# Seeding the score banks with the attention mask: a ScalarE copy into PSUM replaces the per-bank mask matmul, with new semaphores and a reordered tile body

A Trainium2 kernel in raw Bass, reviewed for correctness before it was run.

## The reference

~~~python
import numpy as np
import jax
import jax.numpy as jnp
def _softmax(x, axis=-1):
    return jax.nn.softmax(x, axis=axis)
def _gelu(x):
    return jax.nn.gelu(x, approximate=True)
def _silu(x):
    return jax.nn.silu(x)
def _sigmoid(x):
    return jax.nn.sigmoid(x)
def _layernorm(x, axis=-1, eps=1e-05):
    m = jnp.mean(x, axis=axis, keepdims=True)
    v = jnp.var(x, axis=axis, keepdims=True)
    return (x - m) / jnp.sqrt(v + eps)
def _scatter_add(tgt, idx, src, axis=0):
    return tgt.at[idx].add(src)
def _segment_sum(src, seg, n):
    return jax.ops.segment_sum(src, seg, n)
kernel_name = 'mk_adaln_d1_jaxref_r8_5782fc'
def setup_inputs(seed: int=0):
    np.random.seed(seed)
    _w = jnp.asarray
    def _L0_attn_setup():
        import jax, jax.numpy as jnp
        import numpy as np
        EMBED_DIM = 256
        NUM_HEADS = 16
        HEAD_DIM = EMBED_DIM // NUM_HEADS
        WINDOW = 64
        CHUNK = WINDOW
        SCALE = 1.0 / float(np.sqrt(HEAD_DIM))
        def _sliding_window_attention(q, k, v):
            B, H, S, D = q.shape
            C = CHUNK
            nc = S // C
            qc = q.reshape(B, H, nc, C, D)
            kp = jnp.pad(k, ((0, 0), (0, 0), (C, 0), (0, 0))).reshape(B, H, nc + 1, C, D)
            vp = jnp.pad(v, ((0, 0), (0, 0), (C, 0), (0, 0))).reshape(B, H, nc + 1, C, D)
            kc = jnp.concatenate([kp[:, :, :-1], kp[:, :, 1:]], axis=-2)
            vc = jnp.concatenate([vp[:, :, :-1], vp[:, :, 1:]], axis=-2)
            qa = jnp.arange(C)
            ka = jnp.arange(2 * C)
            diff = C + qa[:, None] - ka[None, :]
            base = (diff >= 0) & (diff <= WINDOW)
            kv_pos = (jnp.arange(nc)[:, None] - 1) * C + ka[None, :]
            mask = base[None, :, :] & (kv_pos >= 0)[:, None, :]
            scores = jnp.einsum('bhncd,bhnkd->bhnck', qc, kc) * SCALE
            scores = jnp.where(mask[None, None], scores, -jnp.inf)
            attn = jax.nn.softmax(scores, axis=-1)
            out = jnp.einsum('bhnck,bhnkd->bhncd', attn, vc)
            return out.reshape(B, H, S, D)
        key = jax.random.key(seed)
        k1, k2, k3 = jax.random.split(key, 3)
        B, S, E = (2, 512, EMBED_DIM)
        x = jax.random.normal(k1, (B, S, E), dtype=jnp.float32)
        w_qkv = jax.random.normal(k2, (3 * E, E), dtype=jnp.float32) * (1.0 / np.sqrt(E))
        w_out = jax.random.normal(k3, (E, E), dtype=jnp.float32) * (1.0 / np.sqrt(E))
        return {'x': x, 'w_qkv': w_qkv, 'w_out': w_out}
    _L0_attn_in = _L0_attn_setup()
    def _L0_ffn_setup():
        import jax, jax.numpy as jnp
        import numpy as np
        from jax import lax
        H = 256
        I = 176
        E = 16
        K = 4
        ISH = 2 * I
        B, S = (4, 256)
        def _router(xf, rg_w, ru_w, extra_scale, extra_bias):
            g = xf @ rg_w.T
            u = xf @ ru_w.T
            scores = jnp.abs(u * jax.nn.silu(g))
            probs = jax.nn.softmax(scores.astype(jnp.float32), axis=-1)
            biased = probs + extra_bias[None, :]
            _, idx = lax.top_k(biased, K)
            orig = 1.0 + probs * extra_scale[None, :]
            w = jnp.take_along_axis(orig, idx, axis=1).astype(xf.dtype)
            return (w, idx)
        key = jax.random.key(seed)
        ks = jax.random.split(key, 12)
        sc = 0.02
        return {'x': jax.random.normal(ks[0], (B, S, H), dtype=jnp.float32), 'rg_w': jax.random.normal(ks[1], (E, H), dtype=jnp.float32) * sc, 'ru_w': jax.random.normal(ks[2], (E, H), dtype=jnp.float32) * sc, 'extra_scale': jnp.zeros((E,), dtype=jnp.float32), 'extra_bias': jnp.zeros((E,), dtype=jnp.float32), 'Wg': jax.random.normal(ks[3], (E, I, H), dtype=jnp.float32) * sc, 'Wu': jax.random.normal(ks[4], (E, I, H), dtype=jnp.float32) * sc, 'Wd': jax.random.normal(ks[5], (E, H, I), dtype=jnp.float32) * sc, 'Sg': jax.random.normal(ks[6], (ISH, H), dtype=jnp.float32) * sc, 'Su': jax.random.normal(ks[7], (ISH, H), dtype=jnp.float32) * sc, 'Sd': jax.random.normal(ks[8], (H, ISH), dtype=jnp.float32) * sc}
    _L0_ffn_in = _L0_ffn_setup()
    _L0_c = _w((lambda *s: np.random.randn(*s).astype(np.float32) * 0.05)(1, 256))
    _L0_wmod = _w((lambda *s: np.random.randn(*s).astype(np.float32) * 0.05)(256, 6 * 256) * 256 ** (-0.5))
    _d = {'L0_attn_x': _L0_attn_in['x'], 'L0_attn_w_qkv': _L0_attn_in['w_qkv'], 'L0_attn_w_out': _L0_attn_in['w_out'], 'L0_ffn_rg_w': _L0_ffn_in['rg_w'], 'L0_ffn_ru_w': _L0_ffn_in['ru_w'], 'L0_ffn_extra_scale': _L0_ffn_in['extra_scale'], 'L0_ffn_extra_bias': _L0_ffn_in['extra_bias'], 'L0_ffn_Wg': _L0_ffn_in['Wg'], 'L0_ffn_Wu': _L0_ffn_in['Wu'], 'L0_ffn_Wd': _L0_ffn_in['Wd'], 'L0_ffn_Sg': _L0_ffn_in['Sg'], 'L0_ffn_Su': _L0_ffn_in['Su'], 'L0_ffn_Sd': _L0_ffn_in['Sd'], 'L0_c': _L0_c, 'L0_wmod': _L0_wmod}
    _x0 = _d['L0_attn_x']
    _d['L0_attn_x'] = jax.random.normal(jax.random.fold_in(jax.random.key(seed), 1), (1, 2048, 256), dtype=_x0.dtype)
    del _x0
    return _d
def reference(L0_attn_x, L0_attn_w_qkv, L0_attn_w_out, L0_ffn_rg_w, L0_ffn_ru_w, L0_ffn_extra_scale, L0_ffn_extra_bias, L0_ffn_Wg, L0_ffn_Wu, L0_ffn_Wd, L0_ffn_Sg, L0_ffn_Su, L0_ffn_Sd, L0_c, L0_wmod):
    def _L0_attn_ref(x, w_qkv, w_out):
        import jax, jax.numpy as jnp
        import numpy as np
        EMBED_DIM = 256
        NUM_HEADS = 16
        HEAD_DIM = EMBED_DIM // NUM_HEADS
        WINDOW = 64
        CHUNK = WINDOW
        SCALE = 1.0 / float(np.sqrt(HEAD_DIM))
        def _sliding_window_attention(q, k, v):
            B, H, S, D = q.shape
            C = CHUNK
            nc = S // C
            qc = q.reshape(B, H, nc, C, D)
            kp = jnp.pad(k, ((0, 0), (0, 0), (C, 0), (0, 0))).reshape(B, H, nc + 1, C, D)
            vp = jnp.pad(v, ((0, 0), (0, 0), (C, 0), (0, 0))).reshape(B, H, nc + 1, C, D)
            kc = jnp.concatenate([kp[:, :, :-1], kp[:, :, 1:]], axis=-2)
            vc = jnp.concatenate([vp[:, :, :-1], vp[:, :, 1:]], axis=-2)
            qa = jnp.arange(C)
            ka = jnp.arange(2 * C)
            diff = C + qa[:, None] - ka[None, :]
            base = (diff >= 0) & (diff <= WINDOW)
            kv_pos = (jnp.arange(nc)[:, None] - 1) * C + ka[None, :]
            mask = base[None, :, :] & (kv_pos >= 0)[:, None, :]
            scores = jnp.einsum('bhncd,bhnkd->bhnck', qc, kc) * SCALE
            scores = jnp.where(mask[None, None], scores, -jnp.inf)
            attn = jax.nn.softmax(scores, axis=-1)
            out = jnp.einsum('bhnck,bhnkd->bhncd', attn, vc)
            return out.reshape(B, H, S, D)
        B, S, E = x.shape
        H, D = (NUM_HEADS, HEAD_DIM)
        qkv = x @ w_qkv.T
        qkv = qkv.reshape(B, S, 3, H, D).transpose(2, 0, 3, 1, 4)
        q, k, v = (qkv[0], qkv[1], qkv[2])
        o = _sliding_window_attention(q, k, v)
        o = o.transpose(0, 2, 1, 3).reshape(B, S, E)
        return o @ w_out.T
    def _L0_ffn_ref(x, rg_w, ru_w, extra_scale, extra_bias, Wg, Wu, Wd, Sg, Su, Sd):
        import jax, jax.numpy as jnp
        import numpy as np
        from jax import lax
        H = 256
        I = 176
        E = 16
        K = 4
        ISH = 2 * I
        B, S = (4, 256)
        def _router(xf, rg_w, ru_w, extra_scale, extra_bias):
            g = xf @ rg_w.T
            u = xf @ ru_w.T
            scores = jnp.abs(u * jax.nn.silu(g))
            probs = jax.nn.softmax(scores.astype(jnp.float32), axis=-1)
            biased = probs + extra_bias[None, :]
            _, idx = lax.top_k(biased, K)
            orig = 1.0 + probs * extra_scale[None, :]
            w = jnp.take_along_axis(orig, idx, axis=1).astype(xf.dtype)
            return (w, idx)
        shape = x.shape
        xf = x.reshape(-1, H)
        w, idx = _router(xf, rg_w, ru_w, extra_scale, extra_bias)
        coeff = jnp.einsum('tk,tke->te', w, jax.nn.one_hot(idx, E, dtype=w.dtype))
        def step(y, ew):
            wg, wu, wd, c = ew
            h = jax.nn.silu(xf @ wg.T) * (xf @ wu.T)
            return (y + h @ wd.T * c[:, None], None)
        y0 = jnp.zeros_like(xf)
        y, _ = lax.scan(step, y0, (Wg, Wu, Wd, coeff.T))
        z = jax.nn.silu(xf @ Sg.T) * (xf @ Su.T) @ Sd.T
        return (y + z).reshape(shape)
    x = L0_attn_x
    mod = (_silu(L0_c) @ L0_wmod).reshape(L0_c.shape[0], 6, 1, -1)
    sa, ca, ga, sb, cb, gb = (mod[:, 0], mod[:, 1], mod[:, 2], mod[:, 3], mod[:, 4], mod[:, 5])
    ga = (2 * (ga >= 0) - 1) * jnp.maximum(jnp.abs(ga), 0.25)
    gb = (2 * (gb >= 0) - 1) * jnp.maximum(jnp.abs(gb), 0.25)
    h = _layernorm(x, axis=-1) * (1 + ca) + sa
    x = x + ga * _L0_attn_ref(h, L0_attn_w_qkv, L0_attn_w_out)
    h = _layernorm(x, axis=-1) * (1 + cb) + sb
    x = x + gb * _L0_ffn_ref(h, L0_ffn_rg_w, L0_ffn_ru_w, L0_ffn_extra_scale, L0_ffn_extra_bias, L0_ffn_Wg, L0_ffn_Wu, L0_ffn_Wd, L0_ffn_Sg, L0_ffn_Su, L0_ffn_Sd)
    return x
_drawn_inputs = setup_inputs
def setup_inputs(seed=0):
    import zlib
    import numpy as np
    out = dict(_drawn_inputs(seed))
    spreads = {'L0_ffn_extra_scale': (0.0, 0.8), 'L0_ffn_extra_bias': (0.0, 0.8)}
    factors = {'L0_ffn_rg_w': 8.0,
     'L0_ffn_ru_w': 8.0,
     'L0_ffn_Wg': 8.0,
     'L0_ffn_Wu': 8.0,
     'L0_ffn_Wd': 8.0,
     'L0_ffn_Sg': 8.0,
     'L0_ffn_Su': 8.0,
     'L0_ffn_Sd': 8.0}
    for name, (base, spread) in spreads.items():
        noise = np.random.default_rng([zlib.crc32(name.encode()), seed]).standard_normal(out[name].shape)
        drawn = base * np.exp(spread * noise) if base else spread * noise
        out[name] = jnp.asarray(drawn.astype(out[name].dtype))
    for name, factor in factors.items():
        out[name] = (out[name] * factor).astype(out[name].dtype)
    return out
~~~

## The kernel before

This version passed the check below.

Parts that the change does not touch are left out, as marked.

~~~python
from contextlib import ExitStack
import concourse.bass as bass
from concourse import mybir
P = 128
S_LEN, D = 2048, 256
HEADS, DH = 16, 16
CH = 64
KD = D // P
TILES = S_LEN // P
GROUPS = TILES // 2
NE, TOPK, FI = 16, 4, 176
FH = FI // 2
SH_I = 2 * FI
EPS = 1e-5
SCALE = 1.0 / DH ** 0.5
BIG = 2.0 ** 100
HALF = 2 * DH
VALID = 3 * HALF
MASKS = 2 * (CH - 1)
WIN = 3 * CH
CAP = S_LEN + P
STEPS = (S_LEN * TOPK + NE * (P - 1)) // P
ONE_V = 2 * DH
VC = ONE_V + 1
WIDE = 3
UNROLL = 24
STEPS_RUN = 8 + -(-(STEPS - 8) // UNROLL) * UNROLL
FIRST = NE // 2
W_GU, W_DN = KD * 2 * FI, 2 * D
TB_PAD, TB_COL = 2, 20
L1_OPS, L2_OPS = 16, 16
R_OPS, P_OPS, RP_OPS = 20, 4, 9
W_EXP = W_GU + W_DN
HW = D + 2 * NE
IDS = D + NE
AHEAD, BY_V = 14, 6
PLACES = TOPK * S_LEN
LD = 3 * 16
# ... lines 39 to 42 left out
ALU = mybir.AluOpType
ACT = mybir.ActivationFunctionType
AX = mybir.AxisListType
# ... lines 46 to 108 left out
def project_qkv(nc, A, T, ctx, own):
    def sb(name, shape, dt=F32):
        return ctx.enter_context(nc.sbuf_tensor(name, shape, dt))
    def pb(name, shape):
        return ctx.enter_context(nc.psum_tensor(name, shape, F32))
    def sem(name):
        return own.enter_context(nc.semaphore(name))
# ... lines 116 to 151 left out
    TH = [pb(f"TH{i}", [P, 512]) for i in range(2)]
    QB = [pb(f"QB{i}", [P, 512]) for i in range(4)]
    VB = [pb(f"VB{i}", [P, 512]) for i in range(2)]
# ... lines 155 to 217 left out
    def _(eng):
# ... lines 219 to 245 left out
        eng.wait_ge(w_ld, 64)
        eng.activation(w_hl[:, :, 0, :], w_raw[:, :, 0:3 * D], ACT.Copy).then_inc(w_hi, 1)
        h_hi(-1, 1, (1,))
        h_hi(0, 0, (0, 1))
        normalise_x(1, 1)
        def group(g, u, i):
            for j, ev in enumerate((q_ev, q_ev, k_ev, k_ev)):
                if j == 0 and runs(g, 1):
                    eng.wait_ge(qk_st, 32 * g)
                eng.wait_ge(qk_mm, 4 * g + j + 1)
                eng.activation(ev[:, 0, j % 2, :], QB[j][:, 0:ev.shape[3]], ACT.Copy).then_inc(qk_hi, 1)
            if runs(g, 0, GROUPS - 3):
                normalise_x(g + 2, u)
            if runs(g, 0, GROUPS - 2):
                h_hi(g + 1, 1 - u, (0, 1))
            for j in range(2):
                eng.wait_ge(v_mm, 2 * g + j + 1)
                plain(eng)
                eng.activation(VW[:, bass.ds(HEADS * (2 * g + j), HEADS), 0:2 * DH].rearrange("p h (w d) -> p w h d", w=2),
                               VB[j][:, :].rearrange("p (w h d) -> p w h d", w=2, h=HEADS), ACT.Copy).then_inc(v_ev, 1)
            if isinstance(g, int) and g == GROUPS - 3:
                eng.wait_ge(wo_dve, KD)
                eng.activation(wo_hl[:, :, 0, :], w_raw[:, :, 3 * D:4 * D], ACT.Copy).then_inc(wo_hi, 1)
        for_groups(eng, group)
    @block.gpsimd
    def _(eng):
# ... lines 272 to 277 left out
        def modulate(g):
            eng.wait_ge(ln1_act, 2 * g + 4)
            if runs(g, 0):
                eng.wait_ge(h1_ready, g + 1)
            eng.tensor_tensor(h_t[:, :, :], xn[:, :, :], mod[:, 1:2, :].broadcast_to([P, 2, D]), ALU.mult).then_inc(ln1_mod, 1)
            eng.wait_ge(ln1_mod, g + 2)
            if runs(g, 0):
                eng.wait_ge(th1_mm, g + 1)
            eng.tensor_tensor(h[:, :, :], h_t[:, :, :], mod[:, 0:1, :].broadcast_to([P, 2, D]), ALU.add).then_inc(h1_ready, 1)
        def carry_on(g, par):
            eng.wait_ge(hT_lo, 2 * g + 1)
# ... lines 289 to 293 left out
            last = b[:, :, 2 * CH:3 * CH]
            eng.tensor_scalar(a[:, :, 0:CH], last.bitcast(F32), 1.0, None, ALU.mult).then_inc(carry, 1)
        eng.wait_ge(mod_cp, 2)
        modulate(-1)
# ... lines 298 to 307 left out
    def _(eng):
# ... lines 309 to 312 left out
        eng.wait_ge(c_exp, 1)
        ch.mark(eng.tensor_scalar(c_tmp[:, 1, :], c_tmp[:, 0, :], 1.0, None, ALU.add)).wait()
        ch.mark(eng.reciprocal(c_tmp[:, 2, :], c_tmp[:, 1, :])).wait()
        ch.mark(eng.tensor_tensor(c_tmp[:, 3, :], c_in[:, :], c_tmp[:, 2, :], ALU.mult)).wait()
        for k in range(KD):
            eng.tensor_scalar(c_col[:, k, :], ones_f[:, :], c_tmp[:, 3, k:k + 1], None, ALU.mult).then_inc(c_col_done, 1)
        def stats(g, par, count):
            ch = Chain(eng, ln1_dve, L1_OPS * (g + 1))
# ... lines 321 to 325 left out
            for j in range(2):
                ch.mark(eng.bn_stats(ln_st[:, j, :], x_in[:, par, j, :]))
            ch.wait(True)
            for j in range(2):
                ch.mark(eng.bn_aggr(ln_mv[:, j, :], ln_st[:, j, :]))
# ... lines 331 to 341 left out
        eng.wait_ge(mod_mm, 1)
        eng.tensor_scalar(mod[:, 0, :], QB[0][:, 0:D], 1.0, None, ALU.mult).then_inc(mod_cp, 1)
        eng.tensor_scalar(mod[:, 1, :], QB[0][:, D:2 * D], 1.0, None, ALU.add).then_inc(mod_cp, 1)
        eng.wait_ge(w_hi, 1)
        eng.tensor_tensor(w_hl[:, :, 1, :], w_raw[:, :, 0:3 * D], f(w_hl[:, :, 0, :]), ALU.subtract).then_inc(w_lo, 1)
# ... lines 347 to 349 left out
        eng.wait_ge(mod_mm, 3)
        eng.tensor_scalar(mod[:, 2, :], VB[0][:, D:2 * D], 1.0, None, ALU.mult).then_inc(mod_cp, 1)
        eng.tensor_scalar(mod[:, 3, :], VB[1][:, 0:D], 1.0, None, ALU.add).then_inc(mod_cp, 1)
        for i, raw in enumerate((VB[0][:, 0:D], VB[1][:, D:2 * D])):
            ch = Chain(eng, gate_dve, 5 * i)
# ... lines 355 to 361 left out
        def constants_and_out_weights():
# ... lines 363 to 365 left out
            eng.wait_ge(k_ld, 80)
            eng.tensor_copy(mask_key[:, :], mk_raw[:, 0, :]).then_inc(cst, 1)
            eng.tensor_copy(mask_qry[:, :], mk_raw[0:MASKS, 1, :]).then_inc(cst, 1)
            eng.tensor_copy(tri[:, :, :], tri_raw[:, :, :]).then_inc(cst, 1)
            for i in range(2):
                eng.tensor_copy(MM[i][0:MASKS, :].rearrange("p (h x) -> p h x", h=HEADS),
                                mk_raw[0:MASKS, 1:2, :].broadcast_to([MASKS, HEADS, P])).then_inc(cst, 1)
            eng.memset(VW[:, 0:TILES * HEADS, ONE_V:VC], 1.0).then_inc(cst, 1)
            eng.memset(VW[:, TILES * HEADS:, :], 0.0).then_inc(cst, 1)
# ... lines 375 to 394 left out
    def _(eng):
        def modulation(b, bank):
            for k in range(KD):
                mm = eng.matmul(bank[:, :], c_col[:, k, :], wmod[:, k, 2 * D * b:2 * D * (b + 1)], start=(k == 0),
# ... lines 399 to 442 left out
                win = slice(CH * j, CH * (j + 2))
                for c in range(2):
                    mm = three(eng, VB[j][:, c * D:(c + 1) * D],
                               [(hT[:, u, k, 0, c, win], hT[:, u, k, 1, c, win], w_hl[:, k, 0, 2 * D:3 * D], w_hl[:, k, 1, 2 * D:3 * D])
                                for k in range(KD)])
                mm.then_inc(v_mm, 1)
        for_groups(eng, group)
def attention_and_routing(nc, A, T, ctx, own):
    def sb(name, shape, dt=F32):
        return ctx.enter_context(nc.sbuf_tensor(name, shape, dt))
    def pb(name, shape):
        return ctx.enter_context(nc.psum_tensor(name, shape, F32))
    def sem(name):
        return own.enter_context(nc.semaphore(name))
    def sems(name, n):
        return [sem(f"{name}{i}") for i in range(n)]
    ident, iota_e, mod, VW, QC, K2, MM = [T[x] for x in ("ident", "iota_e", "mod", "VW", "QC", "K2", "MM")]
    mask_key, mask_qry, tri, r_hl, esc, wo_hl = [T[x] for x in ("mask_key", "mask_qry", "tri", "r_hl", "esc", "wo_hl")]
    half = T["half"]
    Q2 = [sb(f"Q2_{i}", [VALID + 1, HEADS, 2, CH], F32R) for i in range(4)]
    x_res = sb("x_res", [P, 4, D])
    x1 = T["x1"]
    ln_st = sb("ln2_st", [P, 2, 6])
    ln_mv = sb("ln2_mv", [P, 2, 2])
    ln_nw = sb("ln2_nw", [P, 4, 2])
    ln_rs = sb("ln2_rs", [P, 2])
    ln_nm = sb("ln2_nm", [P, 2])
    neg_m = sb("neg_m", [P, 2, HEADS])
    mT = sb("mT", [HEADS, 2, P], F32R)
    prob = sb("prob", [P, 4, 4 * P])
    rden = sb("rden", [P, 2, 8])
    o_n = sb("o_n", [P, D])
    oT = sb("oT", [P, 2, KD, P], F32R)
    xn2 = sb("xn2", [P, 2, D])
    h2t = sb("h2t", [P, 2, D])
    h2T = sb("h2T", [P, 2, 2, KD, P], F32R)
    rt = sb("rt", [P, 10, 2, NE])
    rw = sb("rw", [P, 2, 2, NE])
    r_sm = sb("r_sm", [P, 3, 2])
    pl = sb("pl", [P, 3, 2, NE])
    top8 = sb("top8", [P, 2, 8])
    top8i = sb("top8i", [P, 2, 8], U32)
    pk = sb("pk", [P, 2, 2, 2 * TOPK])
    onehot = sb("onehot", [P, 2, 2, TOPK, NE])
    ohs = sb("ohs", [P, 2, TOPK, NE])
    rank_f = sb("rank_f", [P, 2, NE])
    mask_e = sb("mask_e", [P, 2, 2, NE], F32R)
    msum = sb("msum", [P, 2, 2, NE], F32R)
    tab = sb("tab", [P, 8, NE])
    tab2 = sb("tab2", [P, 2, NE, NE])
    col = sb("col", [P, 8])
    entry_c = sb("entry_c", [P, 2])
    h2, slot_u, disp = T["h2"], T["slot_u"], T["disp"]
    count, steps_c, pad_i, step_i = T["count"], T["steps_c"], T["pad_i"], T["step_i"]
    X, Y = pb("X", [P, 512]), pb("Y", [P, 512])
    SB = [pb(f"SB{i}", [P, 512]) for i in range(2)]
    TB = [pb(f"TB{i}", [P, 512]) for i in range(2)]
    O = pb("O", [P, 2, 512])
    first, xres_ld = sem("first"), sems("xres_ld", 4)
    q_ld, keys_ld, q_spread, kv_zero = sem("q_ld"), sems("keys_ld", 2), sem("q_spread"), sem("kv_zero")
    s_mm, s_red, mt_mm, mt_cp = sem("s_mm"), sem("s_red"), sem("mt_mm"), sem("mt_cp")
    mm_ld = sems("mm_ld", 2)
    st_mm, exp_done, pv_mm, nrm = sem("st_mm"), sem("exp_done"), sem("pv_mm"), sem("nrm")
    to_mm, oT_hi, oT_lo, out_mm, res_done = sem("to_mm"), sem("oT_hi"), sem("oT_lo"), sem("out_mm"), sem("res_done")
    ln2_dve, ln2_act, ln2_mod, h2_ready = [sem(x) for x in ("ln2_dve", "ln2_act", "ln2_mod", "h2_ready")]
    th2_mm, h2T_hi, h2T_lo = sem("th2_mm"), sem("h2T_hi"), sem("h2T_lo")
    x1_st, h2_st = sems("x1_st", 4), sems("h2_st", 2)
    r_mm, r_act, r_dve, r_pool, rank_mm, p_dve = [sem(x) for x in ("r_mm", "r_act", "r_dve", "r_pool", "rank_mm", "p_dve")]
    cnt_mm, cnt_cp, tb, col_mm, step_tab = [sem(x) for x in ("cnt_mm", "cnt_cp", "tb", "col_mm", "step_tab")]
    block = ctx.enter_context(nc.Block())
    x_t = A["x"].rearrange("(c n q) d -> n c q d", c=2, n=TILES)
    LAST, PAIRS = TILES - 1, TILES // 2
    @block.sync
    def _(eng):
        for t in range(4):
            eng.nop(nofuse=True).then_inc(x1_st[t], 32)
        for u in range(2):
            eng.nop(nofuse=True).then_inc(h2_st[u], 32)
        def load_res(n, t):
            if runs(n, 4):
                eng.wait_ge(res_done, n - 3)
                plain(eng)
            for c in range(2):
                eng.dma_start(x_res[c * CH:(c + 1) * CH, t, :], x_t[n, c]).then_inc(xres_ld[t], 16)
        def put_max(n, p2):
            eng.wait_ge(mt_cp, n + 1)
            plain(eng)
            if runs(n, 2):
# ... lines 531 to 551 left out
        def keys_in(g, par, m):
            eng.wait_ge(st_mm, 8 * g - 10 if m == 0 else 8 * g - 8)
            plain(eng)
            load_keys(eng, T, g, par, m, keys_ld[m])
# ... lines 556 to 586 left out
    def _(eng):
        def max_out(n, e, p2):
            eng.wait_ge(mt_mm, n + 1)
            if runs(n, 2):
                eng.wait_ge(mm_ld[p2], 16 * e)
            eng.activation(mT[:, p2, :], Y[0:HEADS, 0:P], ACT.Copy).then_inc(mt_cp, 1)
        def o_hi(m):
            eng.wait_ge(to_mm, m + 1)
            eng.activation(oT[:, 0, :, :], Y[:, 0:D].rearrange("p (k x) -> p k x", k=KD), ACT.Copy).then_inc(oT_hi, 1)
        def normalise_x1(p, u):
            eng.wait_ge(ln2_dve, L2_OPS * (p + 1))
            if runs(p, 1):
                eng.wait_ge(ln2_mod, p)
            for a in range(2):
                eng.activation(xn2[:, a, :], x1[:, 2 * u + a, :], ACT.Identity, bias=ln_nm[:, a:a + 1],
                               scale=ln_rs[:, a:a + 1]).then_inc(ln2_act, 1)
        def h2_hi(p):
            eng.wait_ge(th2_mm, p + 1)
            eng.activation(h2T[:, 0], X[:, :].rearrange("p (a k x) -> p a k x", a=2, k=KD), ACT.Copy).then_inc(h2T_hi, 1)
        def router_exp(g, part):
            if part == 0:
                eng.wait_ge(r_mm, g + 1)
                v = X[:, 0:4 * NE].rearrange("p (a u x) -> p a u x", a=2, u=2)
                eng.activation(rt[:, 0, :, :], v[:, :, 0, :], ACT.Exp, scale=-1.0).then_inc(r_act, 1)
            else:
                eng.wait_ge(r_dve, R_OPS * g + 7)
                eng.activation(rt[:, 6, :, :], rt[:, 5, :, :], ACT.Exp).then_inc(r_act, 1)
        def spread(n, t, c, count):
            if count is not None:
                eng.wait_ge(q_ld, LD * count)
            if runs(n, 4):
                eng.wait_ge(st_mm, 4 * n - 12)
            eng.activation(Q2[t][:, :, c, :], QC[:, :, t % 2, :], ACT.Copy, scale=half[0:VALID + 1, c:c + 1]).then_inc(q_spread, 1)
        def exps(n, q):
            eng.wait_ge(st_mm, 4 * n + q + 1)
            if runs(n, 1):
                eng.wait_ge(pv_mm, 4 * n + q - 3)
            eng.activation(prob[:, q, :], TB[q % 2][:, :], ACT.Exp, scale=SCALE).then_inc(exp_done, 1)
        for n in range(2):
            for c in range(2):
                spread(n, n, c, None)
        max_out(0, 0, 0)
        def tile(n, t, e, i):
            even = t % 2 == 0
            ahead = runs(n, 0, TILES - 3)
            if even and runs(n, 4):
                h2_hi(e - 2)
            exps(n, 0)
            if ahead and not even:
                spread(n + 2, (t + 2) % 4, 0, e + 1)
            exps(n, 1)
            if runs(n, 1):
                o_hi(n - 1)
            if even and runs(n, 4):
                router_exp(e - 2, 0)
            if ahead and even:
                spread(n + 2, (t + 2) % 4, 0, e + 1)
            if not even and runs(n, 3):
                normalise_x1(e - 1, (t // 2 + 1) % 2)
            exps(n, 2)
            if runs(n, 0, TILES - 2):
                max_out(n + 1, e + t % 2, (t + 1) % 2)
            if ahead:
                spread(n + 2, (t + 2) % 4, 1, e + 1)
            exps(n, 3)
            if even and runs(n, 4):
                router_exp(e - 2, 1)
        each_tile(tile)
        h2_hi(PAIRS - 2)
        o_hi(LAST)
        router_exp(PAIRS - 2, 0)
        router_exp(PAIRS - 2, 1)
        eng.wait_ge(pv_mm, 4 * TILES)
        load_raw(eng, A, T, FIRST, FIRST + 4, T["w_rest"])
        load_raw(eng, A, T, FIRST + 4, NE - 1, T["w_rest"])
        normalise_x1(PAIRS - 1, 1)
        h2_hi(PAIRS - 1)
        router_exp(PAIRS - 1, 0)
        router_exp(PAIRS - 1, 1)
    @block.gpsimd
    def _(eng):
        eng.nop(nofuse=True).then_inc(r_pool, RP_OPS)
        for t in range(4):
            r = P * t
            eng.dma_start(T["xs_scr"][NE * CAP + r:NE * CAP + r + P, :], A["spare"][r:r + P, :]).then_inc(disp[t], 16)
        def modulate(p, u, sent):
            eng.wait_ge(ln2_act, 2 * p + 2)
            if runs(p, 1):
                eng.wait_ge(h2_ready, p)
            eng.tensor_tensor(h2t[:, :, :], xn2[:, :, :], mod[:, 3:4, :].broadcast_to([P, 2, D]), ALU.mult).then_inc(ln2_mod, 1)
            eng.wait_ge(ln2_mod, p + 1)
            if sent is not None:
                eng.wait_ge(h2_st[u], 32 * sent + 32)
                for j in range(2):
                    eng.wait_ge(disp[2 * u + j], 16 * TOPK * sent + 16)
            eng.tensor_tensor(h2[:, 2 * u:2 * u + 2, 0:D], h2t[:, :, :], mod[:, 2:3, :].broadcast_to([P, 2, D]), ALU.add).then_inc(h2_ready, 1)
        def weights(g, n, par):
            c = Chain(eng, r_pool, RP_OPS * g + RP_OPS)
            k_of = [onehot[:, par, :, k, :] for k in range(TOPK)]
            eng.wait_ge(r_dve, R_OPS * g + R_OPS)
            c.mark(eng.tensor_tensor(rw[:, 0], rt[:, 7, :, :], esc[:, 0:1, :].broadcast_to([P, 2, NE]), ALU.mult)).wait(True)
            c.mark(eng.tensor_scalar(rw[:, 1], rw[:, 0], 1.0, None, ALU.add)).wait()
            c.mark(eng.tensor_tensor(h2[:, 2 * par:2 * par + 2, D:IDS], mask_e[:, par].bitcast(F32), rw[:, 1], ALU.mult))
            c.mark(eng.tensor_tensor(pl[:, 0], k_of[1], k_of[3], ALU.add))
            c.mark(eng.tensor_tensor(pl[:, 1], k_of[2], k_of[3], ALU.add)).wait(True)
            c.mark(eng.tensor_tensor(pl[:, 2], pl[:, 0], T["ids"][:, bass.ds(n, 2)].unsqueeze(2).broadcast_to([P, 2, NE]), ALU.add)).wait()
            c.mark(eng.tensor_tensor(pl[:, 0], pl[:, 2], pl[:, 1], ALU.add)).wait(True)
            c.mark(eng.tensor_tensor(pl[:, 2], pl[:, 0], pl[:, 1], ALU.add)).wait(True)
            c.mark(eng.tensor_copy(h2[:, 2 * par:2 * par + 2, IDS:HW].bitcast(U32), pl[:, 2]))
            assert c.k == RP_OPS
# ... lines 697 to 724 left out
    def _(eng):
        def f(ap):
            return ap.bitcast(F32)
        def row_max(n, p2, q):
# ... lines 729 to 731 left out
            eng.tensor_reduce(neg_m[:, p2, 4 * q:4 * q + 4], SB[q % 2][:, :].rearrange("p (h x) -> p h x", h=4),
                              AX.X, ALU.max, negate=True).then_inc(s_red, 1)
        def normalise(m):
            eng.wait_ge(pv_mm, 4 * m + 4)
# ... lines 736 to 740 left out
            for c in range(2):
                r = slice(c * CH, (c + 1) * CH)
                eng.tensor_tensor(o_n[r, :].rearrange("p (b h d) -> p b h d", b=2, h=8), v[r, :, :, c * DH:(c + 1) * DH],
                                  rden[r, :, :].unsqueeze(3).broadcast_to([CH, 2, 8, DH]), ALU.mult).then_inc(nrm, 1)
        def o_lo(m):
            eng.wait_ge(oT_hi, m + 1)
# ... lines 747 to 755 left out
        def moments(m, tm, p):
# ... lines 757 to 761 left out
            plain(eng)
            ch.mark(eng.bn_stats(ln_st[:, a, :], x1[:, tm, :])).wait(True)
            ch.mark(eng.bn_aggr(ln_mv[:, a, :], ln_st[:, a, :]))
        def deviations(p):
# ... lines 766 to 777 left out
        def route_scores(g):
            c = Chain(eng, r_dve, R_OPS * g)
            v = X[:, 0:4 * NE].rearrange("p (a u x) -> p a u x", a=2, u=2)
            eng.wait_ge(r_act, 2 * g + 1)
            c.mark(eng.tensor_scalar(rt[:, 1, :, :], rt[:, 0, :, :], 1.0, None, ALU.add)).wait()
            c.mark(eng.reciprocal(rt[:, 2, :, :], rt[:, 1, :, :])).wait()
            c.mark(eng.tensor_tensor(rt[:, 3, :, :], v[:, :, 0, :], rt[:, 2, :, :], ALU.mult)).wait()
            c.mark(eng.tensor_tensor(rt[:, 4, :, :], v[:, :, 1, :], rt[:, 3, :, :], ALU.mult)).wait()
            c.mark(eng.scalar_tensor_tensor(out=rt[:, 9, :, :], in0=rt[:, 4, :, :], scalar=-1.0, in1=rt[:, 4, :, :],
                                            op0=ALU.mult, op1=ALU.max)).wait()
            c.mark(eng.tensor_reduce(r_sm[:, 0, :], rt[:, 9, :, :], AX.X, ALU.max, negate=True)).wait()
            c.mark(eng.tensor_tensor(rt[:, 5, :, :], rt[:, 9, :, :], b3(r_sm[:, 0, :]), ALU.add))
            assert c.k == 7
# ... lines 791 to 799 left out
        def route_choice(g, par):
            c = Chain(eng, r_dve, R_OPS * g + 11)
            c.wait(True)
            for a in range(2):
                c.mark(eng.max(top8[:, a, :], rt[:, 8, a, :]))
            c.wait(True)
            for a in range(2):
                c.mark(eng.max_index(top8i[:, a, :], top8[:, a, :], rt[:, 8, a, :]))
            c.wait()
            c.mark(eng.tensor_scalar(pk[:, par, :, 0:TOPK], top8i[:, :, 0:TOPK], 1.0, None, ALU.mult)).wait()
            c.mark(eng.tensor_tensor(onehot[:, par], pk[:, par, :, 0:TOPK].unsqueeze(3).broadcast_to([P, 2, TOPK, NE]),
                                     iota_e[:, 0:1, :].unsqueeze(1).broadcast_to([P, 2, TOPK, NE]), ALU.is_equal)).wait()
            eng.wait_ge(rank_mm, g + 1)
            with nc.allow_low_precision(reason="zeros and ones"):
# ... lines 814 to 817 left out
        def take_ranks(g):
            eng.wait_ge(rank_mm, g + 2)
            v = X[:, 0:2 * NE].rearrange("p (a x) -> p a x", a=2)
            if g >= 1:
                eng.wait_ge(p_dve, P_OPS * g)
            eng.tensor_tensor(rank_f[:, :, :], v, iota_e[:, 1:2, :].broadcast_to([P, 2, NE]), ALU.add).then_inc(p_dve, 1)
        def place(g):
            par = g % 2
# ... lines 826 to 835 left out
        def steps_table():
# ... lines 837 to 845 left out
            assert c.k == TB_PAD
            c.mark(eng.tensor_tensor(tab2[:, 0], over(count[:, :], True), over(j128, False), ALU.is_gt)).wait()
            c.mark(eng.tensor_reduce(tab[:, 5, :], tab2[:, 0], AX.X, ALU.add)).wait()
            c.mark(eng.tensor_scalar(n_t, tab[:, 5, :], 1.0, None, ALU.max))
            c.mark(eng.tensor_tensor(tab2[:, 1], over(e_row, False), over(e_row, True), ALU.is_le)).wait()
            c.mark(eng.tensor_tensor(tab2[:, 0], tab2[:, 1], over(n_t, False), ALU.mult)).wait()
            c.mark(eng.tensor_reduce(cum, tab2[:, 0], AX.X, ALU.add)).wait()
            c.mark(eng.tensor_tensor(before, cum, n_t, ALU.subtract)).wait()
            c.mark(eng.scalar_tensor_tensor(out=shift, in0=before, scalar=-float(P), in1=e_cap, op0=ALU.mult, op1=ALU.add))
            c.mark(eng.tensor_scalar(tab[:, 5, :], cum, part, None, ALU.is_le)).wait()
            c.mark(eng.tensor_reduce(col[:, 0:1], tab[:, 5, :], AX.X, ALU.add)).wait()
            c.mark(eng.tensor_scalar(tab[:, 7, :], e_row, col[:, 0:1], None, ALU.is_equal)).wait()
            c.mark(eng.tensor_tensor(tab[:, 6, :], tab[:, 7, :], shift, ALU.mult)).wait()
            c.mark(eng.tensor_reduce(col[:, 4:5], tab[:, 6, :], AX.X, ALU.add)).wait()
# ... lines 860 to 866 left out
            eng.tensor_copy(step_i[:, :, :], X[0:1, 0:2 * P].rearrange("p (a x) -> p a x", a=2)).then_inc(step_tab, 1)
        eng.memset(msum[:, 0, 0, :].bitcast(F32), 0.0).then_inc(first, 1)
        for q in range(4):
            row_max(0, 0, q)
# ... lines 871 to 904 left out
        h2_lo(PAIRS - 2)
        o_lo(LAST)
        route_scores(PAIRS - 2)
        residual(LAST, 3, im, PAIRS - 1)
        moments(LAST, 3, PAIRS - 1)
        deviations(PAIRS - 1)
        route_probs(PAIRS - 2)
        route_choice(PAIRS - 2, 0)
        take_ranks(PAIRS - 2)
        place(PAIRS - 2)
        h2_lo(PAIRS - 1)
        route_scores(PAIRS - 1)
        route_probs(PAIRS - 1)
        route_choice(PAIRS - 1, 1)
        take_ranks(PAIRS - 1)
        place(PAIRS - 1)
        eng.wait_ge(cnt_mm, 1)
        eng.tensor_copy(count[:, :], X[:, 0:NE]).then_inc(cnt_cp, 1)
        steps_table()
    @block.tensor
    def _(eng):
        def keys(par, head, j):
            return K2[par][:, head, CH * j:CH * (j + 2)]
        def queries(t, head):
            return Q2[t][:, head].rearrange("p c x -> p (c x)")
        def scores(n, t, q):
            j, par = t % 2, t // 2
            if runs(n, 1) or q >= 2:
                eng.wait_ge(s_red, 4 * n + q - 1)
            bank = SB[q % 2]
            eng.matmul(bank[:, :].rearrange("p (h x) -> p h x", h=4), mask_qry[:, :],
                       mask_key[0:MASKS, :].unsqueeze(1).broadcast_to([MASKS, 4, P]), start=True, stop=True)
            for hh in range(4):
                mm = eng.matmul(bank[:, hh * P:(hh + 1) * P], queries(t, 4 * q + hh), keys(par, 4 * q + hh, j),
                                start=False, stop=True, skip_group_check=True)
            mm.then_inc(s_mm, 1)
        def scores_t(n, t, q):
            j, par, p2 = t % 2, t // 2, t % 2
            if runs(n, 1) or q >= 2:
                eng.wait_ge(exp_done, 4 * n + q - 1)
            bank = TB[q % 2]
            eng.matmul(bank[:, :], mask_key[:, :], MM[p2][:, 4 * P * q:4 * P * (q + 1)], start=True, stop=True)
            for hh in range(4):
                mm = eng.matmul(bank[:, hh * P:(hh + 1) * P], keys(par, 4 * q + hh, j), queries(t, 4 * q + hh),
                                start=False, stop=True, skip_group_check=True)
            mm.then_inc(st_mm, 1)
        def weigh(n, q):
            eng.wait_ge(exp_done, 4 * n + q + 1)
            for hh in range(4):
                head = 4 * q + hh
                at = (head % 8) * VC
                mm = eng.matmul(O[:, head // 8, at:at + WIDE * VC], prob[:, q, hh * P:(hh + 1) * P],
                                VW[:, bass.ds(HEADS * n + head, WIDE), :].rearrange("p h x -> p (h x)"), start=True, stop=True)
            mm.then_inc(pv_mm, 1)
        def transpose_max(n, p2):
            eng.wait_ge(s_red, 4 * n + 4)
            eng.transpose(Y[0:HEADS, 0:P], neg_m[:, p2, :], ident[:, :]).then_inc(mt_mm, 1)
        def transpose_o(m):
            eng.wait_ge(nrm, 3 * m + 3)
# ... lines 964 to 976 left out
            mm.then_inc(th2_mm, 1)
        def router(g):
            eng.wait_ge(h2T_lo, g + 1)
            for a in range(2):
                mm = three(eng, X[:, a * 2 * NE:(a + 1) * 2 * NE],
                           [(h2T[:, 0, a, k, :], h2T[:, 1, a, k, :], r_hl[:, k, 0, :], r_hl[:, k, 1, :]) for k in range(KD)])
            mm.then_inc(r_mm, 1)
        def ranks(g, par):
            eng.wait_ge(r_dve, R_OPS * g + R_OPS)
            for a in range(2):
                eng.matmul(X[:, a * NE:(a + 1) * NE], tri[:, 0, :], mask_e[:, par, a, :], start=True, stop=False)
                mm = eng.matmul(X[:, a * NE:(a + 1) * NE], tri[:, 1, :], msum[:, par, a, :], start=False, stop=True)
            mm.then_inc(rank_mm, 1)
        eng.nop(nofuse=True).then_inc(rank_mm, 1)
        eng.wait_ge(q_spread, 2)
        for q in range(4):
            scores(0, 0, q)
        transpose_max(0, 0)
        eng.wait_ge(q_spread, 4)
        scores(1, 1, 0)
        scores(1, 1, 1)
        def tile(n, t, e, i):
            par, p2, m = (t // 2) % 2, t % 2, n - 1
            even, n1, t1 = t % 2 == 0, n + 1, (t + 1) % 4
            more = runs(n, 0, TILES - 2)
            eng.wait_ge(mm_ld[p2], 16 * e + 16)
            scores_t(n, t, 0)
            if more:
                if not even and runs(n, 3):
                    eng.wait_ge(keys_ld[1], LD * e)
                scores(n1, t1, 2)
            scores_t(n, t, 1)
            if more:
                scores(n1, t1, 3)
            if even and runs(n, 4):
                router(e - 2)
            if runs(n, 1):
                eng.wait_ge(mt_cp, n + 1)
                if runs(n, 2):
                    eng.wait_ge(res_done, m)
                transpose_o(m)
            weigh(n, 0)
            scores_t(n, t, 2)
            if more:
                if runs(n, 1):
                    eng.wait_ge(oT_lo, m + 1)
                else:
                    eng.wait_ge(mt_cp, n + 1)
                transpose_max(n1, (t + 1) % 2)
            weigh(n, 1)
            if runs(n, 1):
                if more:
                    eng.wait_ge(mt_cp, n + 2)
                project_out(m)
            scores_t(n, t, 3)
            weigh(n, 2)
            if not even and runs(n, 5):
                ranks(e - 2, par)
            weigh(n, 3)
            if runs(n, 0, TILES - 3):
# ... lines 1037 to 1058 left out
        eng.wait_ge(p_dve, P_OPS * (PAIRS - 1) + 1)
        eng.matmul(X[:, 0:NE], tri[:, 1, :], msum[:, 0, 0, :], start=True, stop=True).then_inc(cnt_mm, 1)
        eng.wait_ge(tb, TB_COL)
        for a in range(2):
            mm = eng.matmul(X[0:1, a * P:(a + 1) * P], entry_c[:, a:a + 1], ident[:, :], start=True, stop=True)
        mm.then_inc(col_mm, 1)
def experts_and_output(nc, A, T, out, ctx, own):
    def sb(name, shape, dt=F32):
        return ctx.enter_context(nc.sbuf_tensor(name, shape, dt))
    def pb(name, shape):
        return ctx.enter_context(nc.psum_tensor(name, shape, F32))
    def sem(name):
        return own.enter_context(nc.semaphore(name))
# ... lines 1072 to 1075 left out
    NS = STEPS_RUN
    with ExitStack() as last_use:
        to_add = last_use.enter_context(nc.sbuf_tensor("to_add", [P, TILES, D], F32))
# ... lines 1079 to 1087 left out
    with ExitStack() as early:
        first_use = early.enter_context(nc.sbuf_tensor("first_use", [P, 4 * SH_I + 4 * 4 * P], F32))
# ... lines 1090 to 1095 left out
    XT = [pb(f"XT{i}", [P, 512]) for i in range(2)]
    GU = [pb(f"GU{i}", [P, 512]) for i in range(2)]
    HT = [pb(f"HT{i}", [P, 512]) for i in range(2)]
    YP = [pb(f"YP{i}", [P, 512]) for i in range(2)]
# ... lines 1100 to 1124 left out
    KEPT = 2
    LOADED = (1, 0, 2, 3, 4, 5, 6, 7)
    @block.sync
    def _(eng):
# ... lines 1129 to 1148 left out
        for s in range(4):
            load_x(s, s)
        def step(s, r, i, first, last):
            if runs(s, 0, NS - 5):
                load_x(s + 4, r % 4)
# ... lines 1154 to 1184 left out
    def _(eng):
        def x_hi(w, p2):
            eng.wait_ge(xt_mm, w + 1)
            if runs(w, 2):
                eng.wait_ge(gu_mm, w - 1)
            eng.activation(xT[:, p2, 0, :, :], XT[p2][:, 0:D].rearrange("p (k x) -> p k x", k=KD), ACT.Copy).then_inc(xT_hi2, 1)
        def gate(w, p2, bank, width):
            eng.wait_ge(gu_mm, w + 1)
            if runs(w, 2):
                eng.wait_ge(gated, w - 1)
            eng.activation(g_act[:, p2, 0:width], bank[:, 0:width], ACT.Silu).then_inc(silu, 1)
        def a_hi(w, p2, k):
            eng.wait_ge(ht_mm, w + 1)
            if runs(w, 2):
                eng.wait_ge(y_mm, w - 1)
            eng.activation(aT[:, p2, 0, 0:k, :], HT[p2][0:FH, 0:k * P].rearrange("p (k x) -> p k x", k=k), ACT.Copy).then_inc(aT_hi, 1)
        def split_hi(e):
            eng.activation(gu_hi[:, e, :], raw[:, e, 0:W_GU], ACT.Copy).then_inc(w_hi2, 1)
            eng.activation(dn_hi[:, e, :], raw[0:FH, e, W_GU:W_EXP], ACT.Copy).then_inc(w_hi2, 1)
        for e in range(AHEAD):
            if e == 0:
# ... lines 1206 to 1209 left out
            if e == 4:
                eng.wait_ge(sgu_ld, 16)
                eng.activation(sgu_hl[:, :, 0, :, :], sgu_raw[:, :, :, :], ACT.Copy).then_inc(sh_hi, 1)
            if e == 6:
                eng.wait_ge(sdn_gb, 1)
                eng.activation(sdn_hl[:, :, 0, :], sdn_raw[:, :, :], ACT.Copy).then_inc(sh_hi, 1)
        x_hi(0, 0)
        x_hi(1, 1)
        def pick(s, r):
            entry = step_entry(eng, 1, s, NE - 1)
            eng.activation(coef[:, r:r + 1], x_st[:, r % 4, bass.ds(D + entry, 1)], ACT.Copy)
            eng.activation(ids_st[:, r:r + 1], x_st[:, r % 4, bass.ds(IDS + entry, 1)].bitcast(I32), ACT.Copy).then_inc(picked, 1)
        for s in range(2):
            pick(s, s)
        def step(s, r, i, first, last):
            p2 = r % 2
            gate(s, p2, GU[p2], FI)
# ... lines 1227 to 1451 left out
def program(nc, A, out):
    with ExitStack() as keep:
        T = {}
        for name, shape in (("q_scr", (GROUPS, 2, 2, 2, P, P)), ("k_scr", (GROUPS, 2, 2, 2, P, WIN)),
                            ("x1_scr", (S_LEN, D)), ("h2_scr", (S_LEN, D)), ("xs_scr", (NE * CAP + 4 * P, HW)),
                            ("ys_scr", (PLACES + (NE + 4) * P, D))):
            T[name] = nc.dram_tensor(name, shape, F32).ap()
        for name, shape, dt in (("ident", [P, P], F32), ("iota_e", [P, 2, NE], F32), ("gb", [P, D], F32), ("count", [P, NE], F32),
# ... lines 1460 to 1462 left out
            T[name] = keep.enter_context(nc.sbuf_tensor(name, shape, dt))
        T["disp"] = [keep.enter_context(nc.semaphore(f"disp{t}")) for t in range(4)]
        for name in ("w_first", "w_rest", "pad_st"):
            T[name] = keep.enter_context(nc.semaphore(name))
        place = keep.enter_context(ExitStack())
        raw = place.enter_context(nc.sbuf_tensor("raw", [P, NE, W_EXP], F32))
# ... lines 1469 to 1473 left out
        with ExitStack() as shared:
            for name, shape, dt in (("mod", [P, 4, D], F32), ("esc", [P, 2, NE], F32),
# ... lines 1476 to 1479 left out
                T[name] = shared.enter_context(nc.sbuf_tensor(name, shape, dt))
            for name, shape in (("K2", [VALID + 1, HEADS, WIN]),
                                ("MM", [MASKS + 1, HEADS * P])):
                T[name] = [shared.enter_context(nc.sbuf_tensor(f"{name}_{i}", shape, F32R)) for i in range(2)]
# ... lines 1484 to 1488 left out
        with ExitStack() as last_use:
            T["planes"] = last_use.enter_context(nc.sbuf_tensor("planes", [P, TILES, TOPK, D], F32))
        T["lo"] = keep.enter_context(nc.sbuf_tensor("lo", [P, NE, W_EXP], F32R))
        with ExitStack() as ctx:
            experts_and_output(nc, A, T, out, ctx, keep)
def constants():
# ... lines 1495 to 1509 left out
    steps = np.concatenate([w, NE * CAP + P * (w % 4), np.tile(P * e, (P, 1))], 1)
# ... lines 1511 to 1537 left out
def kernel(**inputs):
# ... lines 1539 to 1543 left out
    A = {name[3:]: nc.dram_tensor(name, a.shape, mybir.dt.from_np(a.dtype), kind="ExternalInput").ap()
         for name, a in arrays.items()}
    out = nc.dram_tensor("out_x", (S_LEN, D), F32, kind="ExternalOutput").ap()
# ... lines 1547 to 1550 left out
~~~

## The change

The mask added to the row-max scores is the same 128 by 512 pattern for every tile and head group, yet TensorE rebuilds it with a matmul each time. This version lets TensorE build it once in each `SB` bank. ScalarE saves one copy in `unseen`, and later rounds have ScalarE write that copy into the free bank so that the score matmuls accumulate onto it. The copies (`hide`) are spread between the `exps` calls, and `scores_t(n, t, 1)` moves ahead of the score matmuls so that ScalarE has work while the banks are refilled.

~~~diff
--- before.py
+++ after.py
@@ -466,8 +466,9 @@
     ln_mv = sb("ln2_mv", [P, 2, 2])
     ln_nw = sb("ln2_nw", [P, 4, 2])
     ln_rs = sb("ln2_rs", [P, 2])
     ln_nm = sb("ln2_nm", [P, 2])
+    unseen = sb("unseen", [P, 4 * P])
     neg_m = sb("neg_m", [P, 2, HEADS])
     mT = sb("mT", [HEADS, 2, P], F32R)
     prob = sb("prob", [P, 4, 4 * P])
     rden = sb("rden", [P, 2, 8])
@@ -499,8 +500,9 @@
     TB = [pb(f"TB{i}", [P, 512]) for i in range(2)]
     O = pb("O", [P, 2, 512])
     first, xres_ld = sem("first"), sems("xres_ld", 4)
     q_ld, keys_ld, q_spread, kv_zero = sem("q_ld"), sems("keys_ld", 2), sem("q_spread"), sem("kv_zero")
+    unseen_mm, unseen_cp, s_pre = sem("unseen_mm"), sem("unseen_cp"), sem("s_pre")
     s_mm, s_red, mt_mm, mt_cp = sem("s_mm"), sem("s_red"), sem("mt_mm"), sem("mt_cp")
     mm_ld = sems("mm_ld", 2)
     st_mm, exp_done, pv_mm, nrm = sem("st_mm"), sem("exp_done"), sem("pv_mm"), sem("nrm")
     to_mm, oT_hi, oT_lo, out_mm, res_done = sem("to_mm"), sem("oT_hi"), sem("oT_lo"), sem("out_mm"), sem("res_done")
@@ -621,21 +623,36 @@
             eng.wait_ge(st_mm, 4 * n + q + 1)
             if runs(n, 1):
                 eng.wait_ge(pv_mm, 4 * n + q - 3)
             eng.activation(prob[:, q, :], TB[q % 2][:, :], ACT.Exp, scale=SCALE).then_inc(exp_done, 1)
-        for n in range(2):
-            for c in range(2):
-                spread(n, n, c, None)
+        def hide(n, q):
+            eng.wait_ge(s_red, 4 * n + q - 1)
+            eng.activation(SB[q % 2][:, :], unseen[:, :], ACT.Copy).then_inc(s_pre, 1)
+        eng.wait_ge(unseen_mm, 1)
+        eng.activation(unseen[:, :], SB[0][:, :], ACT.Copy).then_inc(unseen_cp, 1)
+        for c in range(2):
+            spread(0, 0, c, None)
+        eng.wait_ge(unseen_cp, 1)
+        for q in range(2, 4):
+            hide(0, q)
+        for c in range(2):
+            spread(1, 1, c, None)
         max_out(0, 0, 0)
+        for q in range(2):
+            hide(1, q)
         def tile(n, t, e, i):
             even = t % 2 == 0
             ahead = runs(n, 0, TILES - 3)
             if even and runs(n, 4):
                 h2_hi(e - 2)
             exps(n, 0)
+            if runs(n, 0, TILES - 2):
+                hide(n + 1, 2)
             if ahead and not even:
                 spread(n + 2, (t + 2) % 4, 0, e + 1)
             exps(n, 1)
+            if runs(n, 0, TILES - 2):
+                hide(n + 1, 3)
             if runs(n, 1):
                 o_hi(n - 1)
             if even and runs(n, 4):
                 router_exp(e - 2, 0)
@@ -646,10 +663,13 @@
             exps(n, 2)
             if runs(n, 0, TILES - 2):
                 max_out(n + 1, e + t % 2, (t + 1) % 2)
             if ahead:
+                hide(n + 2, 0)
                 spread(n + 2, (t + 2) % 4, 1, e + 1)
             exps(n, 3)
+            if ahead:
+                hide(n + 2, 1)
             if even and runs(n, 4):
                 router_exp(e - 2, 1)
         each_tile(tile)
         h2_hi(PAIRS - 2)
@@ -928,13 +948,17 @@
         def queries(t, head):
             return Q2[t][:, head].rearrange("p c x -> p (c x)")
         def scores(n, t, q):
             j, par = t % 2, t // 2
-            if runs(n, 1) or q >= 2:
-                eng.wait_ge(s_red, 4 * n + q - 1)
             bank = SB[q % 2]
-            eng.matmul(bank[:, :].rearrange("p (h x) -> p h x", h=4), mask_qry[:, :],
-                       mask_key[0:MASKS, :].unsqueeze(1).broadcast_to([MASKS, 4, P]), start=True, stop=True)
+            if n == 0 and q < 2:
+                first = eng.matmul(bank[:, :].rearrange("p (h x) -> p h x", h=4), mask_qry[:, :],
+                                   mask_key[0:MASKS, :].unsqueeze(1).broadcast_to([MASKS, 4, P]), start=True, stop=True)
+                if q == 0:
+                    first.then_inc(unseen_mm, 1)
+                    eng.wait_ge(unseen_cp, 1)
+            else:
+                eng.wait_ge(s_pre, 4 * n + q - 1)
             for hh in range(4):
                 mm = eng.matmul(bank[:, hh * P:(hh + 1) * P], queries(t, 4 * q + hh), keys(par, 4 * q + hh, j),
                                 start=False, stop=True, skip_group_check=True)
             mm.then_inc(s_mm, 1)
@@ -1000,14 +1024,13 @@
             even, n1, t1 = t % 2 == 0, n + 1, (t + 1) % 4
             more = runs(n, 0, TILES - 2)
             eng.wait_ge(mm_ld[p2], 16 * e + 16)
             scores_t(n, t, 0)
+            scores_t(n, t, 1)
             if more:
                 if not even and runs(n, 3):
                     eng.wait_ge(keys_ld[1], LD * e)
                 scores(n1, t1, 2)
-            scores_t(n, t, 1)
-            if more:
                 scores(n1, t1, 3)
             if even and runs(n, 4):
                 router(e - 2)
             if runs(n, 1):
~~~

## The check

The check is the build for the chip, then a run in the instruction-level simulator with its race detector on. The run must end, and the outputs must be finite and agree with the reference within bounds. The ways it can end:

A. it passes
B. a data race: two accesses to the same memory (SBUF, PSUM or DRAM) that nothing orders, a PSUM bank conflict among them
C. a semaphore race: a wait that different increments can meet, or an increment or clear that is not ordered with a wait and can change what the wait sees
D. deadlock or hang: instructions wait on each other for ever, whether the build finds the cycle, the simulator stops, or the run times out
E. NaN or inf turns up in an output or on the way
F. wrong values: finite, but they differ from the reference by more than the check allows
G. a read of memory that was never written or still holds another tile's data, or an access out of bounds
H. the build refuses the kernel: no space, an operand or instruction that the hardware rules do not allow, or a check of the builder such as low-precision accumulation
I. the chip stops the program with an error

## The review, before the run

**Start of the attention block (least trust).** The new handshake has to fit the start-up order of both engines.

- The ScalarE stream begins with `eng.wait_ge(unseen_mm, 1)`. It then copies `SB[0]` into `unseen`, and only afterwards calls `spread(0, 0, c, None)` for two values of `c`.
- `unseen_mm` has one incrementer, `first.then_inc(unseen_mm, 1)`, inside `scores(0, 0, 0)` on TensorE.
- The TensorE prologue is untouched: `eng.nop(...)`, then `eng.wait_ge(q_spread, 2)`, then `scores(0, 0, q)`. The hunk offsets (+20 before `scores`, +24 at `tile`) show nothing changed between them.
- In the shown code `q_spread` is incremented only by `spread` on ScalarE, once per call. Tile 0's two calls supply the 2, and tile 1's two supply the later `eng.wait_ge(q_spread, 4)`. There is no visible nop that preloads it, unlike `x1_st`, `h2_st`, `r_pool` and `rank_mm`.

TensorE therefore needs `q_spread` = 2 before it issues the mask matmul. ScalarE needs that matmul's `unseen_mm` = 1 before it issues its first `spread`. Both counters stay at 0. Before the change the spreads came first on ScalarE with no dependence on TensorE, so the start-up worked. VectorE then waits in `row_max(0, 0, 0)` for `s_mm`, and the rest of the block follows. The mask matmul itself does not need the queries, but it sits behind the wait in an in-order stream.

**Later counts, supposing the start were repaired.**

- `hide` runs in the order (0,2), (0,3), (1,0), (1,1), (1,2) and so on, so `s_pre` after `hide(n, q)` is 4n+q-1. `scores` waits for exactly that value.
- `hide(n, q)` waits `s_red` ≥ 4n+q-1. That is the reduction two rounds earlier, the last reader of bank `q % 2`. Bank reuse is ordered.
- In `tile`, `hide(n+1, 2)` and `hide(n+1, 3)` precede `max_out(n+1)`, whose transpose needs all four reductions. `hide(n+2, 0)` and `hide(n+2, 1)` need reductions (n+1, 2) and (n+1, 3), which are already supplied. No second cycle was found.
- Moving `scores_t(n, t, 1)` up only requires exps through (n-1, 3). The delayed score matmuls read pair keys that the `st_mm` counts in `keys_in` do not release.

**PSUM accumulation.** The Trainium skill's PSUM page says ScalarE writes leave the written-bits alone and that matmuls without a start accumulate where the bit is set. The two `start=True` mask matmuls set the bits over all 512 columns and 128 partitions of `SB[0]` and `SB[1]`. No visible later matmul in those banks uses a start. The seed is kept.

**`unseen`.** It is written once, and `eng.wait_ge(unseen_cp, 1)` orders the write before ScalarE's own reads. TensorE also waits on `unseen_cp` before its score matmuls overwrite `SB[0]`. Each semaphore has one producer.

**Python details.** `first` inside `scores` is local and does not disturb the outer semaphore. `n == 0` would be doubtful on a symbolic index, but `each_tile(tile)` takes no engine, which points to a plain unrolled loop.

**Space.** `unseen` adds 2 KiB per partition and shifts the later tensors of this block. A rough sum of the live tensors, with all of `raw`, lands near 212 KB against about 213 KB usable. It looks tight but plausible. A shift relative to the late `load_raw` region could only matter far later in the run.

**Numerics and dtypes.** The fp32 PSUM to SBUF to PSUM copies keep the mask values. A 4-byte ScalarE write to PSUM is allowed.

Chances: A 2%, B 2%, C 1%, D 89%, E 0.5%, F 1%, G 0.5%, H 4%, I 0%.
Forecast: D.

## The result

The version deadlocked.

~~~text
DeadlockException: Deadlock detected!
simulate(): machine quiescent with 55 timeline(s) still parked — deadlock:
  core 0 I-1535: parked on SemWait { wait: SyncWait { sync_type: semaphore, id: 152, ant_name: Some("q_spread"), wait_mode: sem_ge_imm, wait_value: Some(4), wait_reg: None }, receive_overhead_ns: 0 }
  core 0 I-1892: parked on SemWait { wait: SyncWait { sync_type: semaphore, id: 154, ant_name: Some("unseen_mm"), wait_mode: sem_ge_imm, wait_value: Some(1), wait_reg: None }, receive_overhead_ns: 8 }
  core 0 I-1893: parked on DeviceAcquire { device: Engine { engine: Activation, component: WAIT_STAGE }, role: OTHER, parts: DeviceParts { mask: 65535, mode: 0 } }
  core 0 I-1894: parked on DeviceAcquire { device: Engine { engine: Activation, component: WAIT_STAGE }, role: OTHER, parts: DeviceParts { mask: 65535, mode: 0 } }
  core 0 I-1896: parked on DeviceAcquire { device: Engine { engine: Activation, component: WAIT_STAGE }, role: OTHER, parts: DeviceParts { mask: 65535, mode: 0 } }
  core 0 I-2460: parked on SemWait { wait: SyncWait { sync_type: semaphore, id: 163, ant_name: Some("st_mm"), wait_mode: sem_ge_imm, wait_value: Some(8), wait_reg: None }, receive_overhead_ns: 35 }
  core 0 I-2462: parked on DeviceAcquire { device: Engine { engine: Pool, component: WAIT_STAGE }, role: OTHER, parts: DeviceParts { mask: 65535, mode: 0 } }
  core 0 I-2898: parked on SemWait { wait: SyncWait { sync_type: semaphore, id: 157, ant_name: Some("s_mm"), wait_mode: sem_ge_imm, wait_value: Some(1), wait_reg: None }, receive_overhead_ns: 7 }
  core 0 I-2900: parked on DeviceAcquire { device: Engine { engine: DVE, component: WAIT_STAGE }, role: OTHER, parts: DeviceParts { mask: 65535, mode: 0 } }
  core 0 I-2902: parked on DeviceAcquire { device: Engine { engine: DVE, component: WAIT_STAGE }, role: OTHER, parts: DeviceParts { mask: 65535, mode: 0 } }
  core 0 I-2904: parked on DeviceAcquire { device: Engine { engine: DVE, component: WAIT_STAGE }, role: OTHER, parts: DeviceParts { mask: 65535, mode: 0 } }
  core 0 I-2906: parked on DeviceAcquire { device: Engine { engine: DVE, component: WAIT_STAGE }, role: OTHER, parts: DeviceParts { mask: 65535, mode: 0 } }
  core 0 I-2908: parked on DeviceAcquire { device: Engine { engine: DVE, component: WAIT_STAGE }, role: OTHER, parts: DeviceParts { mask: 65535, mode: 0 } }
  core 0 I-2910: parked on DeviceAcquire { device: Engine { engine: DVE, component: WAIT_STAGE }, role: OTHER, parts: DeviceParts { mask: 65535, mode: 0 } }
[cut]
~~~

## The repair

A later version passed the same check. Against the failing version:

~~~diff
--- before.py
+++ after.py
@@ -621,22 +621,22 @@
             eng.activation(Q2[t][:, :, c, :], QC[:, :, t % 2, :], ACT.Copy, scale=half[0:VALID + 1, c:c + 1]).then_inc(q_spread, 1)
         def exps(n, q):
             eng.wait_ge(st_mm, 4 * n + q + 1)
             if runs(n, 1):
                 eng.wait_ge(pv_mm, 4 * n + q - 3)
             eng.activation(prob[:, q, :], TB[q % 2][:, :], ACT.Exp, scale=SCALE).then_inc(exp_done, 1)
         def hide(n, q):
             eng.wait_ge(s_red, 4 * n + q - 1)
             eng.activation(SB[q % 2][:, :], unseen[:, :], ACT.Copy).then_inc(s_pre, 1)
+        for c in range(2):
+            spread(0, 0, c, None)
         eng.wait_ge(unseen_mm, 1)
         eng.activation(unseen[:, :], SB[0][:, :], ACT.Copy).then_inc(unseen_cp, 1)
-        for c in range(2):
-            spread(0, 0, c, None)
         eng.wait_ge(unseen_cp, 1)
         for q in range(2, 4):
             hide(0, q)
         for c in range(2):
             spread(1, 1, c, None)
         max_out(0, 0, 0)
         for q in range(2):
             hide(1, q)
         def tile(n, t, e, i):
~~~

## Why

**The cycle, in code order.** On TensorE, the prologue is `eng.nop(nofuse=True).then_inc(rank_mm, 1)`, then `eng.wait_ge(q_spread, 2)`, then `scores(0, 0, q)`. Inside `scores(0, 0, 0)` the first instruction is the mask matmul, which carries `first.then_inc(unseen_mm, 1)`. So the only increment of `unseen_mm` stands after the wait on `q_spread`.

On ScalarE, the new order is `eng.wait_ge(unseen_mm, 1)`, then the copy into `unseen`, then `spread(0, 0, c, None)` for two values of `c`. In the code shown, `spread` is the only place that increments `q_spread`. So the first increments of `q_spread` stand after the wait on `unseen_mm`.

TensorE is held at 0 of 2 on `q_spread`, and ScalarE at 0 of 1 on `unseen_mm`. Each holds, behind its own wait, the increment the other needs. Before the change ScalarE opened with four `spread` calls. With `count` None and `n` below 4 they appear to take neither of the waits inside `spread`, so nothing waited on TensorE there.

**How the message follows.** I-1892 is parked on `unseen_mm` with `wait_value: Some(1)`. I-1893, I-1894 and I-1896 are parked on the Activation engine's `WAIT_STAGE` behind it. I-2898 is parked on `s_mm` at 1, with DVE instructions queued behind it. `row_max(0, 0, 0)` is VectorE's first consumer of scores, and `s_mm` first rises at the end of `scores(0, 0, 0)`. I-2460, parked on `st_mm` at 8, comes just before a Pool entry in the list. It is downstream too, since `scores_t` runs later on TensorE.

The `q_spread` line shows 4, not 2. It cannot be TensorE's own `eng.wait_ge(q_spread, 4)`, because that stands after all four `scores(0, 0, q)`, and the first of those would have raised `unseen_mm`. The entries rise by number and I-1535 comes before the Activation entries, so it is most likely a wait in the `sync` block, in lines left out. TensorE's park at 2 would fall in the part marked `[cut]`. It is deduced, not printed.

**The repair.** It moves one two-line loop, `for c in range(2):` with `spread(0, 0, c, None)`, above `eng.wait_ge(unseen_mm, 1)`. Tile 0's two spreads raise `q_spread` to 2, so TensorE passes its wait and issues the mask matmul, and `unseen_mm` becomes 1. ScalarE then copies `SB[0]`, and `unseen_cp` becomes 1. TensorE passes `eng.wait_ge(unseen_cp, 1)` and finishes the first two score rounds. VectorE raises `s_red` to 1 and 2, which releases `hide(0, 2)` and `hide(0, 3)`.

Tile 1's spreads may stay after those two calls. TensorE's wait at 4 comes only after `scores(0, 0, 3)` and `transpose_max(0, 0)`, and neither needs them.

This is a cure. The dependency cycle is gone, no wait was weakened, and the whole check passed afterwards.

**Not involved.** The repaired version keeps the `unseen` allocation, the `s_pre` arithmetic, the `hide` calls inside `tile`, the earlier `scores_t(n, t, 1)`, the mask seeding through ScalarE and ScalarE's own `eng.wait_ge(unseen_cp, 1)`. They passed with it.

**Not settled.** Moving TensorE's wait on `q_spread` below the mask matmul should also break the cycle (not run). The exact line that produced I-1535 is not shown.

## On a chip

The same two waits would hang a chip: each engine's in-order stream waits for a semaphore that, in the code shown, only the other raises, and neither wait depends on timing. This rests on the code and on the Trainium skill's "Debugging Trainium Hangs" page, which lists an unsatisfiable set of semaphore waits among the causes of kernel-level hangs. No chip run is shown.

## The review in hindsight

The forecast and the cause were right. The deciding step was: "TensorE therefore needs `q_spread` = 2 before it issues the mask matmul. ScalarE needs that matmul's `unseen_mm` = 1 before it issues its first `spread`." It got there by finding the one place in the code shown that raises each semaphore and setting it against the wait above it on the same engine. It also checked from the hunk offsets that the TensorE prologue had not moved.

There are two small weaknesses, neither of which touches the outcome. The review named only TensorE's waits on `q_spread`, while the tool shows a waiter at 4 that cannot be TensorE's. That waiter probably sits in lines left out, so this is no fault of reading.

On `n == 0` it said that `each_tile(tile)` "points to a plain unrolled loop". The body is called with `n`, `t` and `e` as separate arguments, which also fits a symbolic `n` beside a static `t`, so the call alone does not settle it. The calls of `scores` shown in `tile` pass `n1 = n + 1`, and `hide(n + 2, 0)` indicates that lines left out pass `n + 2`, so the tile 0 branch is not wanted there; how a symbolic `n` would compare with 0 is not shown. The repaired version keeps that line and passes.

## What to carry to other kernels

When a new handshake is added between two in-order engines, write down for each side its first wait and the instruction or instructions that satisfy it, then look at what stands above them on the other engine. Start-up code deserves this most, because a counter that nothing has preloaded is still at 0 and no earlier trip has supplied it. In a deadlock report, a wait value that differs from the expected one may belong to another engine, so place it by code order before building on it.
